# Second expert product: the three-term sum split into a double-width high part and a low part, with a separate side accumulator

A Trainium2 kernel in raw Bass, reviewed for correctness before it was run.

## The reference

~~~python
import numpy as np
import jax
import jax.numpy as jnp
def _softmax(x, axis=-1):
    return jax.nn.softmax(x, axis=axis)
def _gelu(x):
    return jax.nn.gelu(x, approximate=True)
def _silu(x):
    return jax.nn.silu(x)
def _sigmoid(x):
    return jax.nn.sigmoid(x)
def _layernorm(x, axis=-1, eps=1e-05):
    m = jnp.mean(x, axis=axis, keepdims=True)
    v = jnp.var(x, axis=axis, keepdims=True)
    return (x - m) / jnp.sqrt(v + eps)
def _scatter_add(tgt, idx, src, axis=0):
    return tgt.at[idx].add(src)
def _segment_sum(src, seg, n):
    return jax.ops.segment_sum(src, seg, n)
kernel_name = 'mk_seq_postln_d1_jaxref_r4_5e6651'
def setup_inputs(seed: int=0):
    np.random.seed(seed)
    _w = jnp.asarray
    def _L0_attn_setup():
        import math
        import jax, jax.numpy as jnp
        import numpy as np
        B, S, DIM, HEADS = (1, 512, 256, 16)
        HEAD_DIM = DIM // HEADS
        key = jax.random.key(seed)
        ks = jax.random.split(key, 6)
        scale = DIM ** (-0.5)
        x = jax.random.normal(ks[0], (B, S, DIM), jnp.float32)
        wq = jax.random.normal(ks[1], (DIM, DIM), jnp.float32) * scale
        wk = jax.random.normal(ks[2], (DIM, DIM), jnp.float32) * scale
        wv = jax.random.normal(ks[3], (DIM, DIM), jnp.float32) * scale
        wo = jax.random.normal(ks[4], (DIM, DIM), jnp.float32) * scale
        pope_bias = -jax.random.uniform(ks[5], (HEADS, HEAD_DIM), jnp.float32) * 3.0
        return {'x': x, 'wq': wq, 'wk': wk, 'wv': wv, 'wo': wo, 'pope_bias': pope_bias}
    _L0_attn_in = _L0_attn_setup()
    def _L0_ffn_setup():
        import math
        import jax, jax.numpy as jnp
        import numpy as np
        D_MODEL = 256
        D_HIDDEN = 1024
        N_EXPERTS = 8
        TOP_K = 2
        CAPACITY_FACTOR = 1.25
        key = jax.random.key(seed)
        ks = jax.random.split(key, 8)
        s = 0.02
        x = jax.random.normal(ks[0], (4, 512, D_MODEL), dtype=jnp.float32)
        router_w = jax.random.normal(ks[1], (D_MODEL, N_EXPERTS), dtype=jnp.float32) * s
        router_b = jnp.zeros((N_EXPERTS,), dtype=jnp.float32)
        w1 = jax.random.normal(ks[2], (N_EXPERTS, D_MODEL, D_HIDDEN), dtype=jnp.float32) * s
        b1 = jnp.zeros((N_EXPERTS, D_HIDDEN), dtype=jnp.float32)
        w2 = jax.random.normal(ks[3], (N_EXPERTS, D_HIDDEN, D_MODEL), dtype=jnp.float32) * s
        b2 = jnp.zeros((N_EXPERTS, D_MODEL), dtype=jnp.float32)
        return {'x': x, 'router_w': router_w, 'router_b': router_b, 'w1': w1, 'b1': b1, 'w2': w2, 'b2': b2}
    _L0_ffn_in = _L0_ffn_setup()
    _d = {'L0_attn_x': _L0_attn_in['x'], 'L0_attn_wq': _L0_attn_in['wq'], 'L0_attn_wk': _L0_attn_in['wk'], 'L0_attn_wv': _L0_attn_in['wv'], 'L0_attn_wo': _L0_attn_in['wo'], 'L0_attn_pope_bias': _L0_attn_in['pope_bias'], 'L0_ffn_router_w': _L0_ffn_in['router_w'], 'L0_ffn_router_b': _L0_ffn_in['router_b'], 'L0_ffn_w1': _L0_ffn_in['w1'], 'L0_ffn_b1': _L0_ffn_in['b1'], 'L0_ffn_w2': _L0_ffn_in['w2'], 'L0_ffn_b2': _L0_ffn_in['b2']}
    _x0 = _d['L0_attn_x']
    _d['L0_attn_x'] = jax.random.normal(jax.random.fold_in(jax.random.key(seed), 1), (4, 1024, 256), dtype=_x0.dtype)
    del _x0
    return _d
def reference(L0_attn_x, L0_attn_wq, L0_attn_wk, L0_attn_wv, L0_attn_wo, L0_attn_pope_bias, L0_ffn_router_w, L0_ffn_router_b, L0_ffn_w1, L0_ffn_b1, L0_ffn_w2, L0_ffn_b2):
    def _L0_attn_ref(x, wq, wk, wv, wo, pope_bias):
        import math
        import jax, jax.numpy as jnp
        import numpy as np
        B, S, DIM, HEADS = (1, 512, 256, 16)
        HEAD_DIM = DIM // HEADS
        B_, S_, C = x.shape
        H = HEADS
        D = C // H
        q = jnp.einsum('bsc,oc->bso', x, wq).reshape(B_, S_, H, D).transpose(0, 2, 1, 3)
        k = jnp.einsum('bsc,oc->bso', x, wk).reshape(B_, S_, H, D).transpose(0, 2, 1, 3)
        v = jnp.einsum('bsc,oc->bso', x, wv).reshape(B_, S_, H, D).transpose(0, 2, 1, 3)
        inv_freqs = 10000.0 ** (-(jnp.arange(D, dtype=jnp.float32) / D))
        pos = jnp.arange(S_, dtype=jnp.float32)
        freqs = pos[:, None] * inv_freqs[None, :]
        bias = jnp.clip(pope_bias, -2.0 * math.pi, 0.0)
        freqs_with_bias = freqs[None, :, :] + bias[:, None, :]
        q_mag = jax.nn.softplus(q)
        k_mag = jax.nn.softplus(k)
        qp = freqs[None, None, :, :]
        kp = freqs_with_bias[None, :, :, :]
        q_embed = jnp.stack([q_mag * jnp.cos(qp), q_mag * jnp.sin(qp)], axis=-1).reshape(B_, H, S_, 2 * D)
        k_embed = jnp.stack([k_mag * jnp.cos(kp), k_mag * jnp.sin(kp)], axis=-1).reshape(B_, H, S_, 2 * D)
        scores = jnp.einsum('bhsd,bhtd->bhst', q_embed, k_embed) / D ** 0.5
        attn = jax.nn.softmax(scores, axis=-1)
        out = jnp.einsum('bhst,bhtd->bhsd', attn, v)
        out = out.transpose(0, 2, 1, 3).reshape(B_, S_, C)
        return jnp.einsum('bsc,oc->bso', out, wo)
    def _L0_ffn_ref(x, router_w, router_b, w1, b1, w2, b2):
        import math
        import jax, jax.numpy as jnp
        import numpy as np
        D_MODEL = 256
        D_HIDDEN = 1024
        N_EXPERTS = 8
        TOP_K = 2
        CAPACITY_FACTOR = 1.25
        B, T, D = x.shape
        N = B * T
        E = N_EXPERTS
        capacity = max(1, math.ceil(N / E * CAPACITY_FACTOR))
        x_flat = x.reshape(N, D)
        logits = x_flat.astype(jnp.float32) @ router_w + router_b
        gates = jax.nn.softmax(logits, axis=-1)
        _, topk_idx = jax.lax.top_k(gates, TOP_K)
        expert_mask = jax.nn.one_hot(topk_idx, E, dtype=jnp.int32).sum(1)
        pos = jnp.cumsum(expert_mask, axis=0) - 1
        expert_mask = expert_mask * (pos < capacity)
        valid = expert_mask > 0
        pos_c = jnp.where(valid, pos, capacity)
        e_idx = jnp.broadcast_to(jnp.arange(E), (N, E))
        dispatched = x_flat[:, None, :] * valid[:, :, None].astype(x.dtype)
        buf = jnp.zeros((E, capacity + 1, D), x.dtype).at[e_idx.ravel(), pos_c.ravel()].add(dispatched.reshape(N * E, D))
        buf = buf[:, :capacity]
        h = jax.nn.gelu(jnp.einsum('ecd,edh->ech', buf, w1) + b1[:, None, :], approximate=False)
        out = jnp.einsum('ech,ehd->ecd', h, w2) + b2[:, None, :]
        pos_g = jnp.minimum(pos_c, capacity - 1)
        gathered = out[e_idx, pos_g]
        weights = (gates * valid).astype(x.dtype)
        y = jnp.einsum('ned,ne->nd', gathered, weights)
        return y.reshape(B, T, D)
    x = L0_attn_x
    x = _layernorm(x + _L0_attn_ref(x, L0_attn_wq, L0_attn_wk, L0_attn_wv, L0_attn_wo, L0_attn_pope_bias), axis=-1)
    x = _layernorm(x + _L0_ffn_ref(x, L0_ffn_router_w, L0_ffn_router_b, L0_ffn_w1, L0_ffn_b1, L0_ffn_w2, L0_ffn_b2), axis=-1)
    return x
_drawn_inputs = setup_inputs
def setup_inputs(seed=0):
    import zlib
    import numpy as np
    out = dict(_drawn_inputs(seed))
    spreads = {'L0_ffn_router_b': (0.0, 0.473), 'L0_ffn_b1': (0.0, 0.8), 'L0_ffn_b2': (0.0, 0.4)}
    factors = {}
    for name, (base, spread) in spreads.items():
        noise = np.random.default_rng([zlib.crc32(name.encode()), seed]).standard_normal(out[name].shape)
        drawn = base * np.exp(spread * noise) if base else spread * noise
        out[name] = jnp.asarray(drawn.astype(out[name].dtype))
    for name, factor in factors.items():
        out[name] = (out[name] * factor).astype(out[name].dtype)
    return out
~~~

## The kernel before

This version passed the check below.

Parts that the change does not touch are left out, as marked.

~~~python
from contextlib import ExitStack
import concourse.bass as bass
from concourse import mybir
F32 = mybir.dt.float32
F32R = mybir.dt.float32r
BF16 = mybir.dt.bfloat16
I32 = mybir.dt.int32
ALU = mybir.AluOpType
ACT = mybir.ActivationFunctionType
AX = mybir.AxisListType
P = 128
BATCH, SEQ, DIM, HEADS = 4, 1024, 256, 16
HD = DIM // HEADS
EXPERTS, HIDDEN = 8, 1024
TOKENS = BATCH * SEQ
CAP = -(-TOKENS * 5 // (EXPERTS * 4))
SLOTS = EXPERTS * CAP
EPS = 1e-5
PI = 3.1415927410125732
KC = DIM // P
TB = SEQ // P
GH = 4
GROUPS = HEADS // GH
HALF = SEQ // 2
STEPS = 2 * TB
NG = BATCH * GROUPS
NSTEP = NG * STEPS
ROWS = 2 * HD
TERMS = ((0, 0), (0, 1), (1, 0))
BOUND = 60.0
ST = CAP // P
HK = HIDDEN // P
CH = CAP // 2
GATES = DIM
TOKEN = DIM + EXPERTS
WIDE = TOKEN + 1
OOB = 2 * SLOTS
# ... lines 38 to 75 left out
UNITS = [(b, 0, TB) for b in range(BATCH - 1)] + [(BATCH - 1, 0, TB // 2), (BATCH - 1, TB // 2, TB)]
ORDER = [(blk // 2, blk % 2) for blk in range(2 * NG - 4)] + [(NG - 2, 0), (NG - 1, 0), (NG - 2, 1), (NG - 1, 1)]
LOOP = dict(tile=(10, 11, 12, 13, 15, 18, 19, 21), rstd=22, norm=24, exp=27, pairs=(25, 26, 29, 33), top=28,
            place=34)
TAIL = [LOOP] * (BATCH - 1) + [
    dict(tile=(-10, -9, -7, -6), rstd=-4, norm=-4, pairs=(-4, -3), exp=-3, top=-3, place=0),
    dict(place=1)]
def build(nc, x_d, xT_d, wq_d, wk_d, wv_d, wo_d, bias_d, wr_d, br_d, w1_d, b1_d, w2_d, b2_d,
# ... lines 84 to 92 left out
    split_d = nc.dram_tensor("split_scratch", (2, BATCH, 2, HEADS, 2 * HD, SEQ), F32).ap()
    disp_d = nc.dram_tensor("dispatched", (SLOTS, WIDE), F32).ap()
    sum_d = nc.dram_tensor("sum_scratch", (TOKENS + CAP, DIM), F32).ap()
    with ExitStack() as both:
        sb2 = lambda name, shape, dt=F32: both.enter_context(nc.sbuf_tensor(name, shape, dt))
# ... lines 98 to 113 left out
def attention(nc, jobs, soft_at, number, first, last, x_d, xT_d, wq_d, wk_d, wv_d, wo_d, bias_d, wr_d, br_d,
              trig_d, ident_d, tri_d, blocks_d, rev_d, base_d, blank_d, number_d, wop_d, woz_d, w1_d, w2_d,
              split_d, disp_d, sum_d, ident, areas, out):
    with ExitStack() as ctx:
        sb = lambda name, shape, dt=F32: ctx.enter_context(nc.sbuf_tensor(name, shape, dt))
        sem = lambda name: ctx.enter_context(nc.semaphore(name))
# ... lines 120 to 153 left out
        NPB, NSB = 4, 3
# ... lines 155 to 175 left out
        spsum = [ctx.enter_context(nc.psum_tensor(f"spsum{i}", [P, 2, HALF], F32)) for i in range(NSB)]
        opsum = ctx.enter_context(nc.psum_tensor("opsum", [P, HALF], F32))
        misc = ctx.enter_context(nc.psum_tensor("misc", [P, HALF], F32))
# ... lines 179 to 210 left out
        GEN = 2 * GH * TB
        NCONST = 8
# ... lines 213 to 238 left out
        def splits_at(s):
            return softplus_at(s - 1)
        def sums_at(s, part):
            if s in [NSTEP - n * TB + (1, 1, 2)[part] for n in (1, 2)]:
                return s // TB - 1
# ... lines 244 to 272 left out
        def store(eng, c, i):
# ... lines 274 to 277 left out
            for part in range(2):
                eng.dma_start(split_d[qk, b, part, 8 * ct:8 * ct + 8, :, HALF * half:HALF * (half + 1)]
                              .rearrange("h (d t) n -> (h d) t n", t=2),
                              split_of(u)[:, part].bitcast(F32)
                              ).then_inc(s_store[i] if c else s_first[i], 16)
        def write_x1(eng, u, done):
            b, t0, t1 = UNITS[u]
# ... lines 285 to 288 left out
        def _(sp):
# ... lines 290 to 308 left out
            def fill_direct(i):
                qk, cols = i % 2, slice(HALF * (i // 2), HALF * (i // 2 + 1))
                for part, ready in ((0, s_hi), (1, s_split)):
                    sp.wait_ge(ready, i + 1)
                    for t in range(2):
                        sp.dma_start(stacks[0][t:P:2, qk, part, cols].bitcast(F32),
                                     split_of(i)[0:GH * HD, part, t].bitcast(F32)).then_inc(s_direct[i], 16)
            def fill(grp):
                b, h0, par = grp // GROUPS, GH * (grp % GROUPS), grp % 2
# ... lines 318 to 397 left out
        def _(pool):
# ... lines 399 to 424 left out
            def save(u):
                if UNITS[u][0] < BATCH - 1:
                    write_x1(pool, u, s_x1d)
                pool.wait_ge(s_x1, rows_ready[u + 1])
                pool.wait_ge(s_idx, 2 * u + (2 if UNITS[u][0] < BATCH - 1 else 1))
                pool.wait_ge(s_zero, 32)
            def scatter_rows(u, t, k):
                pool.indirect_dma_start(
                    disp_d, bass.IndirectOffsetOnAxis(ap=scatter_idx[:, k, t:t + 1], axis=0),
                    ress[UNITS[u][0] % 2][:, t, :], None, bounds_check=SLOTS - 1,
                    oob_is_err=False).then_inc(s_scat, 16)
            def scatters_at(u, t):
                b, t0, t1 = UNITS[u]
# ... lines 438 to 492 left out
        def _(act):
# ... lines 494 to 537 left out
            def weight_halves():
# ... lines 539 to 542 left out
                act.wait_ge(s_score, 2 * (NSTEP - TB))
                act.copy(w2s[:, 0], raw2).then_inc(s_whi, 1)
            def gates_exp(u):
                _, t0, t1 = UNITS[u]
# ... lines 547 to 580 left out
        def _(pe):
            def begin(job):
# ... lines 583 to 591 left out
                elif kind in ("norms", "count"):
                    pe.wait_ge(s_free, 3 if kind == "norms" else 4)
            def x_loaded(b, half):
                if b:
# ... lines 596 to 598 left out
            def run(job):
# ... lines 600 to 632 left out
                elif kind == "tile":
                    b = UNITS[c][0]
                    pe.wait_ge(s_aT, 16 * GH * (2 * GROUPS * (b + 1) if b < BATCH - 1 else 2 * NG - 2))
                    for k in range(KC):
                        ins = pe.matmul(misc[:, 0:TOKEN], aTs[b % 2][:, k, P * i:P * (i + 1)], woT[:, k, :],
# ... lines 638 to 693 left out
            def row_maxima(grp, s0):
                par = grp % 2
                pe.wait_ge(s_free, sum(len(jobs_at(i)) for i in range(first, s0)))
                filled(pe, grp)
                base = (GEN + 2) * grp
# ... lines 699 to 807 left out
        def _(dve):
# ... lines 809 to 821 left out
            link(dve.scalar_tensor_tensor(ang[:, 2, :], ang[:, 1, :], -1.0, ang[:, 1, :], ALU.mult, ALU.min))
            tell(dve.tensor_scalar(ang[:, 2, :], ang[:, 2, :], PI / 2, None, ALU.add), s_angle)
            link(dve.memset(opsum[:], 0.0))
            dve.wait_ge(s_sin, 1)
            link(dve.tensor_scalar(ang[:, 5, :], ang[:, 3, :], -1.0, None, ALU.mult))
            link(dve.tensor_scalar(ang[:, 4, :], ang[:, 4, :], -1.0, None, ALU.mult))
            def key_angles(ct, cols):
                cosb, sinb, nsinb = ang[:, 4, ct:ct + 1], ang[:, 5, ct:ct + 1], ang[:, 3, ct:ct + 1]
                for t, first_factor in ((0, nsinb), (1, sinb)):
                    link(dve.tensor_scalar(ktrig[:, ct, t, cols], qtrig[:, 1 - t, cols], first_factor, None,
                                           ALU.mult))
                    link(dve.scalar_tensor_tensor(ktrig[:, ct, t, cols], qtrig[:, t, cols], cosb,
                                                  ktrig[:, ct, t, cols], ALU.mult, ALU.add))
            def first_raw(u):
                dve.wait_ge(s_soft, u + 1)
                tell(dve.scalar_tensor_tensor(raw_of(u)[:], bank(("qk", 0, u))[:], 0.0, soft_of(u)[:],
                                              ALU.max, ALU.add), s_raw)
                dve.sem_inc(s_free, 1)
                counts[s_free.name] = counts.get(s_free.name, 0) + 1
            def first_product(u):
                qk, half = u % 2, u // 2
                table = ktrig[:, 0] if qk else qtrig
                tell(dve.tensor_tensor(embs[u % 2][:], raw_of(u)[:].unsqueeze(1).to_broadcast((P, 2, HALF)),
                                       table[:, :, HALF * half:HALF * (half + 1)], ALU.mult), s_emb)
            def first_rest(u):
                if u % 2:
                    tell(dve.tensor_copy(split_of(u)[:, 0], embs[u % 2][:]), s_hi)
                else:
                    dve.wait_ge(s_hi, u + 1)
                    counts[s_hi.name] = u + 1
                tell(dve.tensor_tensor(split_of(u)[:, 1], embs[u % 2][:], split_of(u)[:, 0].bitcast(F32),
                                       ALU.subtract), s_split)
            def centre():
                dve.wait_ge(s_mean, 1)
                tell(dve.scalar_tensor_tensor(wv[:, :, DIM:], banks[6][:, 0:EXPERTS].unsqueeze(1).to_broadcast(
                    (P, KC, EXPERTS)), -1.0 / DIM, wr[:], ALU.mult, ALU.add), s_centred)
            def first_batch():
                dve.wait_ge(s_trig[0], 16)
# ... lines 860 to 881 left out
            def split_unit(c, i):
                u = 4 * c + i
                raw, soft = raws[u % 2], softs[u % 2]
                dve.wait_ge(s_soft, u + 1)
                tell(dve.scalar_tensor_tensor(raw[:], raw[:], 0.0, soft[:], ALU.max, ALU.add), s_raw)
                encode(c, i)
            def encode(c, i):
                ct, qk, half = c % KC, i % 2, i // 2
                u = 4 * c + i
                raw = raw_of(u)
                table, emb = qtrig if qk == 0 else ktrig[:, ct], embs[u % 2]
                if u >= 2:
                    dve.wait_ge(s_split, u - 1)
# ... lines 895 to 901 left out
            def read_out(job):
# ... lines 903 to 931 left out
                elif kind == "tile":
                    b, t0, t1 = UNITS[c]
                    res = ress[b % 2]
                    if i == t0:
                        dve.wait_ge(s_res, 16 * (b + 1))
                    link(dve.tensor_tensor(rt[:, 2, i], misc[:, DIM:TOKEN], xlog[:, b % 2, i], ALU.add))
                    tell(dve.tensor_tensor(res[:, i, 0:DIM], misc[:, 0:DIM], res[:, i, 0:DIM], ALU.add), s_free)
                    link(dve.bn_stats(stats[:, i, :], res[:, i, 0:DIM]))
                    link(dve.bn_aggr(mv[:, i, :], stats[:, i, :]))
# ... lines 941 to 945 left out
            def tell_variances(T):
                link(dve.tensor_scalar(lnt[:, 0, 1, T], mv[:, T, 1], 1 + EPS, EPS * EPS, ALU.mult, ALU.add))
                tell(dve.tensor_scalar(lnt[:, 0, 0, T], mv[:, T, 1], EPS, None, ALU.add), s_var)
            def second_scale(b):
                link(dve.tensor_tensor(again[:, b], lnt[:, 4, 1], lnt[:, 0, 0], ALU.mult))
# ... lines 951 to 953 left out
            def logits(t0, t1):
                T, n = slice(t0, t1), t1 - t0
                link(dve.tensor_tensor(rt[:, 0, T], rt[:, 2, T], wide(lnt[:, 4, 0, T], n), ALU.mult))
                link(dve.tensor_tensor(rt[:, 0, T], rt[:, 0, T],
                                       br[:].unsqueeze(1).to_broadcast((P, n, EXPERTS)), ALU.add))
                link(dve.tensor_reduce(rs[:, 0, T], rt[:, 0, T], AX.X, ALU.max))
                tell(dve.tensor_tensor(rt[:, 1, T], rt[:, 0, T], wide(rs[:, 0, T], n), ALU.subtract),
# ... lines 961 to 971 left out
            def last_unit():
                u = len(UNITS) - 1
                b, t0, t1 = UNITS[u]
                T = slice(t0, t1)
                link(dve.tensor_copy(ress[b % 2][:, T, TOKEN], token_no[:, TB * b + t0:TB * b + t1]))
                for t in range(t0, t1):
                    dve.wait_ge(s_last, t - t0 + 1)
                    link(dve.bn_stats(stats[:, t, :], last_bank(t)[:, 0:DIM]))
                    link(dve.bn_aggr(mv[:, t, :], stats[:, t, :]))
                    link(dve.tensor_tensor(rt[:, 2, t], last_bank(t)[:, DIM:TOKEN], xlog[:, b % 2, t], ALU.add))
                tell_variances(T)
                dve.wait_ge(s_rstd, u + 1)
# ... lines 984 to 1005 left out
            def top_two(u):
# ... lines 1007 to 1009 left out
                for k in range(2):
                    pick = rt[:, 4 + k, T]
                    if k == 0:
                        link(dve.scalar_tensor_tensor(rt[:, 7, T], below, 0.0, rev[:, T], ALU.is_equal, ALU.mult))
                    else:
                        link(dve.tensor_reduce(rs[:, 4, T], rt[:, 3, T], AX.X, ALU.max))
                        link(dve.tensor_tensor(rt[:, 7, T], rt[:, 3, T], wide(rs[:, 4, T], n), ALU.is_equal))
# ... lines 1017 to 1019 left out
                    if k == 0:
                        link(dve.scalar_tensor_tensor(rt[:, 3, T], pick, -1e30, below, ALU.mult, ALU.add))
                tell(dve.tensor_tensor(mask[:, T], rt[:, 4, T], rt[:, 5, T], ALU.add), s_mask)
            def slots(u, pos):
                b, t0, t1 = UNITS[u]
                T, n = slice(t0, t1), t1 - t0
                dve.wait_ge(s_gexp, u + 1)
                link(dve.tensor_reduce(rs[:, 1, T], rt[:, 0, T], AX.X, ALU.add))
                link(dve.reciprocal(rs[:, 2, T], rs[:, 1, T]))
                link(dve.tensor_tensor(ress[b % 2][:, T, GATES:GATES + EXPERTS], rt[:, 0, T], wide(rs[:, 2, T], n),
                                       ALU.mult))
                link(dve.tensor_scalar(rt[:, 8, T], pos, float(CAP), float(OOB), ALU.is_gt, ALU.mult))
                tell(dve.tensor_tensor(rt[:, 9, T], pos, slot_base[:, T], ALU.add), s_free)
                link(dve.tensor_tensor(rt[:, 9, T], rt[:, 9, T], rt[:, 8, T], ALU.add))
                if t0 == 0 and b:
                    dve.wait_ge(s_scat, 16 * 2 * TB * b)
                for k in range(2):
                    link(dve.tensor_tensor(rt[:, 10 + k, T], rt[:, 4 + k, T], rt[:, 9, T], ALU.mult))
                    with nc.allow_low_precision(reason="whole numbers below 2 ** 24: exact"):
                        tell(dve.tensor_reduce(scatter_idx[:, k, T], rt[:, 10 + k, T], AX.X, ALU.add), s_idx)
                if u < len(UNITS) - 1:
                    with nc.allow_low_precision(reason="counts of tiles, below 256: exact"):
                        link(dve.tensor_reduce(rs[:, 6, 0:EXPERTS], mask[:, T].rearrange("p t e -> p e t"),
                                               AX.X, ALU.add))
                        link(dve.tensor_tensor(before[:], before[:], rs[:, 6, 0:EXPERTS], ALU.add))
            def read_outputs(blk):
                dve.wait_ge(s_pv, TB * (blk + 1))
                if blk:
                    dve.wait_ge(s_norm, blk)
                tell(dve.tensor_copy(oraw[:], opsum[:]), s_ofree)
            def sums(part):
                if part == 0:
                    link(dve.stream_shuffle(oden[:], oraw[:], [HD] * 32))
                    return
                half = oden[:, HALF // 2 * (part - 1):HALF // 2 * part]
                tell(dve.reciprocal(half, half), s_sums)
            def general_maxima(grp):
# ... lines 1057 to 1072 left out
            for s in range(last + 1):
# ... lines 1074 to 1089 left out
                if s == 3:
                    key_angles(1, slice(0, SEQ))
                for part in range(3):
                    if sums_at(s, part) is not None:
                        sums(part)
                if (u := tail_at(s, "norm")) is not None:
                    norm(u)
# ... lines 1097 to 1100 left out
            second_scale(BATCH - 1)
            for n, (raw_w, parts_w) in enumerate(((raw1, w1s), (raw2, w2s))):
                dve.wait_ge(s_whi, n + 1)
                rows = raw_w.shape[1] // 2
                for part in (slice(0, rows), slice(rows, 2 * rows)):
                    dve.tensor_tensor(parts_w[:, 1, part], raw_w[:, part], parts_w[:, 0, part].bitcast(F32),
                                      ALU.subtract)
def idle_products(pe, bank, square, count):
    for _ in range(count):
        pe.matmul(bank, square[:], square[:], start=True, stop=True)
def newton(dve, link, lnt):
    link(dve.tensor_tensor(lnt[:, 3], lnt[:, 2], lnt[:, 2], ALU.mult))
    link(dve.tensor_tensor(lnt[:, 3], lnt[:, 3], lnt[:, 0], ALU.mult))
    link(dve.tensor_scalar(lnt[:, 3], lnt[:, 3], -0.5, 1.5, ALU.mult, ALU.add))
    link(dve.tensor_tensor(lnt[:, 4], lnt[:, 2], lnt[:, 3], ALU.mult))
def experts(nc, w1_d, b1_d, w2_d, b2_d, tile_d, disp_d, sum_d, ident, areas, out):
    with ExitStack() as ctx:
        sb = lambda name, shape, dt=F32: ctx.enter_context(nc.sbuf_tensor(name, shape, dt))
        sem = lambda name: ctx.enter_context(nc.semaphore(name))
        raw1, raw2, w1s_0, w2s_0 = weight_views(areas)
        w1s = [w1s_0, sb("w1s", [P, 2, KC, HIDDEN], F32R)[:]]
        w2s = [w2s_0, sb("w2s", [P, 2, HK, DIM], F32R)[:]]
        b1 = sb("b1", [P, EXPERTS, HK])
        b2 = sb("b2", [P, EXPERTS, DIM])
        tile_no = sb("tile_no", [P, ST])
        both_rows = sb("rows", [P, 2 * ST * WIDE])
        rows = [both_rows[:, ST * WIDE * i:ST * WIDE * (i + 1)].rearrange("p (t d) -> p t d", t=ST)
                for i in range(2)]
        gate = [sb(f"gate{i}", [P, ST]) for i in range(2)]
        extra = sb("extra", [P, ST])
        add_idx = [sb(f"add_idx{i}", [P, ST], I32) for i in range(3)]
        xe = [sb(f"xe{i}", [P, 2, KC, CAP], F32R) for i in range(2)]
        NH = 3
        hraw = [sb(f"hraw{i}", [P, CAP]) for i in range(NH)]
        hid = sb("hid", [P, 2 * HK * CAP], F32R)
        hids = hid[:].rearrange("p (s k n) -> p s k n", s=2, k=HK)
        others = sb("others", [P, ST, DIM])
        eo = [sb(f"eo{i}", [P, ST, DIM]) for i in range(2)]
        stats = sb("stats2", [P, ST, 6])
        mv = [sb(f"mv2_{i}", [P, ST, 2]) for i in range(2)]
        lnt = [sb(f"lnt2_{i}", [P, 6, ST]) for i in range(2)]
        rows_out = out.rearrange("b s d -> (b s) d")
        LAST = EXPERTS - 1
        hp = [ctx.enter_context(nc.psum_tensor(f"hp{i}", [P, 2, HALF], F32)) for i in range(2)]
        yp = [ctx.enter_context(nc.psum_tensor(f"yp{i}", [P, HALF], F32)) for i in range(2)]
        tp = [ctx.enter_context(nc.psum_tensor(f"tp{i}", [P, HALF], F32)) for i in range(2)]
        s_b1, s_bias, s_tile = sem("s_b1"), sem("s_bias2"), sem("s_tile")
        s_w1, s_w1hi, s_w1lo = sem("s_w1"), sem("s_w1hi"), sem("s_w1lo")
        s_w2, s_w2hi, s_w2lo = sem("s_w2"), sem("s_w2hi"), sem("s_w2lo")
        s_rows = [sem(f"s_rows{i}") for i in range(2)]
        s_first = [sem(f"s_first_rows{t}") for t in range(ST)]
        s_turn, s_xhi, s_turned = sem("s_turn"), sem("s_xhi"), sem("s_turned")
        s_h, s_gelu, s_hhi, s_hid = sem("s_h"), sem("s_gelu"), sem("s_hhi"), sem("s_hid")
        s_y, s_z, s_index = sem("s_y"), sem("s_z"), sem("s_index")
        s_gather = [sem(f"s_gather{t}") for t in range(ST)]
        s_sum, s_out = sem("s_sum"), sem("s_out")
        s_var, s_rstd, s_shift, s_final = sem("s_var2"), sem("s_rstd2"), sem("s_shift"), sem("s_final")
        s_chain, s_actchain = sem("s_chain2"), sem("s_actchain2")
        block = ctx.enter_context(nc.Block())
        @block.sync
        def _(sp):
            def load_rows(e):
                if e >= 2:
                    sp.wait_ge(s_index, e - 1)
                sp.dma_start(rows[e % 2], disp_d[e * CAP:(e + 1) * CAP].rearrange("(t p) d -> p t d", p=P)
                             ).then_inc(s_rows[e % 2], 16)
            def load_weights(e):
                if e >= 2:
                    sp.wait_ge(s_w1lo, KC * (e - 1))
                sp.dma_start(raw1, w1_d[e].rearrange("(k p) n -> p k n", p=P)).then_inc(s_w1, 16)
                if e >= 2:
                    sp.wait_ge(s_w2lo, KC * (e - 1))
                sp.dma_start(raw2, w2_d[e].rearrange("(k p) n -> p k n", p=P)).then_inc(s_w2, 16)
            for t in range(ST):
                sp.dma_start(rows[0][:, t], disp_d[P * t:P * (t + 1)]).then_inc(s_first[t], 16)
            sp.dma_start(b1[:], b1_d).then_inc(s_b1, 16)
            sp.dma_start(tile_no[:], tile_d).then_inc(s_tile, 16)
            load_rows(1)
            load_weights(1)
            sp.dma_start(b2[:].rearrange("p e d -> p (e d)"), b2_d.to_broadcast((P, EXPERTS * DIM))
                         ).then_inc(s_bias, 16)
            for e in range(2, EXPERTS):
                load_rows(e)
                load_weights(e)
        @block.gpsimd
        def _(pool):
            def gather_sums(e, t):
                pool.indirect_dma_start(
                    others[:, t, :], None, sum_d,
                    bass.IndirectOffsetOnAxis(ap=add_idx[e % 3][:, t:t + 1], axis=0),
                    bounds_check=TOKENS + CAP - 1).then_inc(s_gather[t], 16)
# ... lines 1192 to 1196 left out
            def store_outputs(e, t):
# ... lines 1198 to 1200 left out
                pool.indirect_dma_start(
                    rows_out, bass.IndirectOffsetOnAxis(ap=add_idx[e % 3][:, t:t + 1], axis=0),
                    eo[e % 2][:, t, :], None, bounds_check=TOKENS - 1, oob_is_err=False).then_inc(s_out, 16)
            for e in range(EXPERTS):
                if e:
                    store_sums(e - 1, ST - 1)
                if e >= 2:
                    pool.wait_ge(s_h, HK * e + 2)
                    store_outputs(e - 2, 3)
                pool.wait_ge(s_index, e + 1)
# ... lines 1211 to 1213 left out
                for t in range(ST):
                    pool.wait_ge(s_h, HK * e + 3 + t)
                    gather_sums(e, t)
                if e >= 2:
                    pool.wait_ge(s_h, HK * (e + 1))
                    store_outputs(e - 2, 4)
                for t in range(ST - 1):
                    if e < LAST:
                        store_sums(e, t)
                    if e and t:
                        store_outputs(e - 1, t - 1)
            for t in range(ST - 2, ST):
                store_outputs(LAST - 1, t)
            for t in range(ST):
                store_outputs(LAST, t)
            pool.wait_ge(s_out, 16 * ST * EXPERTS)
        @block.tensor
        def _(pe):
            def turn(e, t):
                n = ST * e + t
                if e:
                    pe.wait_ge(s_rows[e % 2], 16 * ((e + 1) // 2))
                else:
                    pe.wait_ge(s_first[t], 16)
                if n >= 2:
                    pe.wait_ge(s_turned, n - 1)
                for k in range(KC):
                    ins = pe.transpose(tp[n % 2][:, P * k:P * (k + 1)],
                                       rows[e % 2][:, t, P * k:P * (k + 1)], ident[:])
                ins.then_inc(s_turn, 1)
            def outputs(e, t, first, end):
                n = ST * e + t
                if first == 0 and n >= 2:
                    pe.wait_ge(s_z, n - 1)
                for m in range(first, end):
                    if t == 0:
                        pe.wait_ge(s_hid, HK * e + m + 1)
                    for i, (a, b) in enumerate(TERMS):
                        ins = pe.matmul(yp[n % 2][:, 0:DIM], hids[:, a, m, P * t:P * (t + 1)],
                                        w2s[e % 2][:, b, m, :], start=m == 0 and i == 0,
                                        stop=m == HK - 1 and i == 2)
                if end == HK:
                    ins.then_inc(s_y, 1)
            idle_products(pe, yp[1][:, 0:P], ident, 8)
            for t in range(ST):
                turn(0, t)
            for e in range(EXPERTS):
                if e:
                    pe.wait_ge(s_w1lo, KC * e)
                for m in range(HK):
                    n = HK * e + m
                    if n >= 2:
                        pe.wait_ge(s_gelu, n - 1)
                    for h in range(2):
                        if m == 0:
                            pe.wait_ge(s_turned, ST * e + -(-CH * (h + 1) // P))
                        for k in range(KC):
                            for i, (a, b) in enumerate(TERMS):
                                ins = pe.matmul(hp[n % 2][:, h, 0:CH],
                                                w1s[e % 2][:, b, k, P * m:P * (m + 1)],
                                                xe[e % 2][:, a, k, CH * h:CH * (h + 1)],
                                                start=k == 0 and i == 0, stop=k == KC - 1 and i == 2)
                    ins.then_inc(s_h, 1)
                if e:
                    pe.wait_ge(s_w2lo, KC * e)
                for t, first, end in ((0, 0, HK - 1), (1, 0, HK // 2), (0, HK - 1, HK), (1, HK // 2, HK),
                                      *((t, 0, HK) for t in range(2, ST))):
                    if first == 0 and e + 1 < EXPERTS:
                        turn(e + 1, t)
                    outputs(e, t, first, end)
        @block.scalar
        def _(act):
            def first_half(e):
                act.wait_ge(s_w1, 16 * e)
                if e >= 2:
                    act.wait_ge(s_h, HK * (e - 1))
                act.copy(w1s[e % 2][:, 0], raw1).then_inc(s_w1hi, 1)
            def second_half(e):
                act.wait_ge(s_w2, 16 * e)
                if e >= 2:
                    act.wait_ge(s_y, ST * (e - 1))
                act.copy(w2s[e % 2][:, 0], raw2).then_inc(s_w2hi, 1)
            def turned_high(e, t):
                n = ST * e + t
                if t == 0 and e >= 2:
                    act.wait_ge(s_h, HK * (e - 1))
                act.wait_ge(s_turn, n + 1)
                act.copy(xe[e % 2][:, 0, :, P * t:P * (t + 1)],
                         tp[n % 2][:, 0:DIM].rearrange("p (k n) -> p k n", k=KC)).then_inc(s_xhi, 1)
            def rstd_guess(n, e, T):
                act.wait_ge(s_var, n + 1)
                act.activation(lnt[e % 2][:, 1, T], lnt[e % 2][:, 0, T], ACT.Ln).then_inc(s_actchain, 1)
                act.wait_ge(s_actchain, n + 1)
                act.activation(lnt[e % 2][:, 2, T], lnt[e % 2][:, 1, T], ACT.Exp, scale=-0.5).then_inc(s_rstd, 1)
            def normalise(n, e, tiles):
                act.wait_ge(s_shift, n + 1)
                if e < LAST:
                    act.wait_ge(s_sum, 16 * ST * (e + 1))
                for t in tiles:
                    act.activation(eo[e % 2][:, t, :], eo[e % 2][:, t, :], ACT.Identity,
# ... lines 1314 to 1317 left out
            for e in range(EXPERTS):
                for m in range(HK):
                    n = HK * e + m
                    act.wait_ge(s_h, n + 1)
                    if n >= NH:
# ... lines 1323 to 1327 left out
                    act.wait_ge(s_gelu, n + 1)
                    act.copy(hids[:, 0, m], hraw[n % NH][:]).then_inc(s_hhi, 1)
                if e:
                    act.preload_act_table_set("natural_log_exp_and_others")
# ... lines 1332 to 1349 left out
        def _(dve):
# ... lines 1351 to 1355 left out
            def turned(e, t):
                n = ST * e + t
                if t == 0 and e >= 2:
                    dve.wait_ge(s_h, HK * (e - 1))
                dve.wait_ge(s_turn, n + 1)
                src = tp[n % 2][:, 0:DIM].rearrange("p (k n) -> p k n", k=KC)
# ... lines 1362 to 1365 left out
                dve.tensor_tensor(lo, src, hi.bitcast(F32), ALU.subtract).then_inc(s_turned, 1)
            def remainder(e, t):
                k = t % KC
                if t < KC:
# ... lines 1370 to 1372 left out
                elif t < 2 * KC:
                    part = slice(HK // KC * k, HK // KC * (k + 1))
                    dve.wait_ge(s_w2hi, e)
                    dve.tensor_tensor(w2s[e % 2][:, 1, part], raw2[:, part],
                                      w2s[e % 2][:, 0, part].bitcast(F32), ALU.subtract
                                      ).then_inc(s_w2lo, 1)
            def index(e):
                if e:
                    dve.wait_ge(s_rows[e % 2], 16 * ((e + 1) // 2))
                else:
                    dve.wait_ge(s_tile, 16)
                    for t in range(ST):
                        dve.wait_ge(s_first[t], 16)
                token = rows[e % 2][:, :, TOKEN]
                if e >= 3:
                    dve.wait_ge(s_out, 16 * ST * (e - 2))
                link(dve.tensor_copy(gate[e % 2][:], rows[e % 2][:, :, GATES + e]))
                link(dve.scalar_tensor_tensor(extra[:], token, float(TOKENS), tile_no[:],
                                              ALU.is_ge, ALU.mult))
                dve.tensor_tensor(add_idx[e % 3][:], extra[:], token, ALU.add).then_inc(s_index, 1)
                dve.wait_ge(s_index, e + 1)
            def variance(e, t):
                link(dve.bn_stats(stats[:, t, :], eo[e % 2][:, t, :]))
                link(dve.bn_aggr(mv[e % 2][:, t, :], stats[:, t, :]))
            def tell_variances(n, e, T):
                dve.tensor_scalar(lnt[e % 2][:, 0, T], mv[e % 2][:, T, 1], EPS, None, ALU.add).then_inc(s_var, 1)
                dve.wait_ge(s_var, n + 1)
            def scale_and_shift(n, e, T):
                dve.wait_ge(s_rstd, n + 1)
                newton(dve, link, lnt[e % 2][:, :, T])
                dve.scalar_tensor_tensor(lnt[e % 2][:, 5, T], mv[e % 2][:, T, 0], -1.0, lnt[e % 2][:, 4, T],
                                         ALU.mult, ALU.mult).then_inc(s_shift, 1)
            def prepare(e, t):
                n, g = ST * e + t, gate[e % 2][:, t:t + 1]
                if n == 0:
                    dve.wait_ge(s_bias, 16)
                dve.wait_ge(s_gather[t], 16 * (e + 1))
                link(dve.scalar_tensor_tensor(others[:, t, :], b2[:, e, :], g, others[:, t, :], ALU.mult, ALU.add))
            def add_own(e, t):
                n, g = ST * e + t, gate[e % 2][:, t:t + 1]
                if t == 0 and e >= 2:
                    dve.wait_ge(s_out, 16 * ST * (e - 1))
                dve.wait_ge(s_y, n + 1)
                dve.scalar_tensor_tensor(eo[e % 2][:, t, :], yp[n % 2][:, 0:DIM], g, others[:, t, :],
                                         ALU.mult, ALU.add).then_inc(s_z, 1)
                dve.wait_ge(s_z, n + 1)
            for t in range(ST):
                turned(0, t)
            for e in range(EXPERTS):
                for m in range(HK):
                    n = HK * e + m
                    dve.wait_ge(s_hhi, n + 1)
                    if m == 0 and e:
                        dve.wait_ge(s_y, ST * e)
                    dve.tensor_tensor(hids[:, 1, m], hraw[n % NH][:], hids[:, 0, m].bitcast(F32),
                                      ALU.subtract).then_inc(s_hid, 1)
                    if m == 1:
                        index(e)
                    if e and 2 <= m < 2 + ST:
                        variance(e - 1, m - 2)
                if e:
                    tell_variances(e - 1, e - 1, slice(0, ST))
                for t in range(ST):
                    if e + 1 < EXPERTS and t >= 2:
                        turned(e + 1, t)
                    prepare(e, t)
                    if e and t == 0:
                        scale_and_shift(e - 1, e - 1, slice(0, ST))
                    if e == LAST and t:
                        scale_and_shift(LAST + t - 1, e, slice(t - 1, t))
                    add_own(e, t)
                    if e + 1 < EXPERTS:
                        if t < 2:
                            turned(e + 1, t)
                        if t:
                            remainder(e + 1, t - 1)
                    if e == LAST:
                        variance(e, t)
                        tell_variances(LAST + t, e, slice(t, t + 1))
            scale_and_shift(LAST + ST - 1, LAST, slice(ST - 1, ST))
def kernel(L0_attn_x, L0_attn_wq, L0_attn_wk, L0_attn_wv, L0_attn_wo, L0_attn_pope_bias,
           L0_ffn_router_w, L0_ffn_router_b, L0_ffn_w1, L0_ffn_b1, L0_ffn_w2, L0_ffn_b2):
    import numpy as np
    import concourse.bacc as bacc
    from concourse.bass_utils import run_bass_kernel_spmd
    def parts(a):
        a = np.asarray(a)
        return np.ascontiguousarray(a.reshape(-1, P, a.shape[1]).transpose(1, 0, 2))
    x = np.asarray(L0_attn_x)
    pos = np.arange(SEQ, dtype=np.float32)
    inv = (10000.0 ** -(np.arange(HD) / HD)).astype(np.float32)
    angle = (pos[None, :] * inv[:, None]).astype(np.float32).astype(np.float64)
    trig = np.stack([np.cos(angle), np.sin(angle)], axis=1).astype(np.float32)
    e = np.arange(EXPERTS, dtype=np.float32)
    last = np.zeros((GH, ROWS, DIM), np.float32)
    last[:, :HD] = np.asarray(L0_attn_wo).T[-GH * HD:].reshape(GH, HD, DIM)
    last = last.reshape(P, DIM)
    arrays = {
        "x": np.ascontiguousarray(x.reshape(BATCH, TB, P, DIM).transpose(0, 2, 1, 3)),
        "xT": np.ascontiguousarray(x.reshape(BATCH, SEQ, KC, P).transpose(0, 3, 2, 1)),
        "wq": parts(np.asarray(L0_attn_wq).T),
        "wk": parts(np.asarray(L0_attn_wk).T),
        "wv": parts(np.asarray(L0_attn_wv).T),
        "wo": parts(np.asarray(L0_attn_wo).T),
        "bias": np.ascontiguousarray(np.asarray(L0_attn_pope_bias).reshape(KC, P).T),
        "wr": parts(L0_ffn_router_w),
        "br": np.asarray(L0_ffn_router_b).reshape(1, EXPERTS),
        "w1": np.ascontiguousarray(L0_ffn_w1),
        "b1": np.ascontiguousarray(np.asarray(L0_ffn_b1).reshape(EXPERTS, HK, P).transpose(2, 0, 1)),
        "w2": np.ascontiguousarray(L0_ffn_w2),
        "b2": np.ascontiguousarray(np.asarray(L0_ffn_b2).reshape(1, EXPERTS * DIM)),
        "trig": np.ascontiguousarray(np.tile(trig, (P // HD, 1, 1))),
# ... lines 1485 to 1487 left out
        "rev": np.tile(EXPERTS - e, (P, TB)).astype(np.float32),
        "base": np.tile(e * CAP - 1, (P, TB)).astype(np.float32),
# ... lines 1490 to 1493 left out
        "tile": np.tile(P * np.arange(ST, dtype=np.float32), (P, 1)),
    }
    nc = bacc.Bacc("TRN2", target_bir_lowering=False, num_devices=1)
    args = [nc.dram_tensor(f"in_{n}", a.shape, mybir.dt.from_np(a.dtype), kind="ExternalInput").ap()
            for n, a in arrays.items()]
    out = nc.dram_tensor("out", (BATCH, SEQ, DIM), F32, kind="ExternalOutput").ap()
# ... lines 1500 to 1503 left out
~~~

## The change

The second expert matmul multiplies the hidden activations by `w2` in three split-precision terms, which cost three 256-column matmuls per chunk. The new version streams both halves of `w2` against the high half of the hidden values in one 512-column matmul. That fills both halves of a `yp` tile, so each stationary load serves more columns and the high part can start on `s_hhi`, before the low halves exist. The vector engine folds the upper half into `others` once `s_yside` reports it complete, while the tensor engine finishes the low part, and one weight remainder moves to the last tile to keep the vector queue short.

~~~diff
--- before.py
+++ after.py
@@ -1150,8 +1150,9 @@
         s_rows = [sem(f"s_rows{i}") for i in range(2)]
         s_first = [sem(f"s_first_rows{t}") for t in range(ST)]
         s_turn, s_xhi, s_turned = sem("s_turn"), sem("s_xhi"), sem("s_turned")
         s_h, s_gelu, s_hhi, s_hid = sem("s_h"), sem("s_gelu"), sem("s_hhi"), sem("s_hid")
+        s_yside = sem("s_yside")
         s_y, s_z, s_index = sem("s_y"), sem("s_z"), sem("s_index")
         s_gather = [sem(f"s_gather{t}") for t in range(ST)]
         s_sum, s_out = sem("s_sum"), sem("s_out")
         s_var, s_rstd, s_shift, s_final = sem("s_var2"), sem("s_rstd2"), sem("s_shift"), sem("s_final")
@@ -1240,19 +1241,27 @@
                 for k in range(KC):
                     ins = pe.transpose(tp[n % 2][:, P * k:P * (k + 1)],
                                        rows[e % 2][:, t, P * k:P * (k + 1)], ident[:])
                 ins.then_inc(s_turn, 1)
-            def outputs(e, t, first, end):
+            def high_part(e, t, first, end):
                 n = ST * e + t
                 if first == 0 and n >= 2:
                     pe.wait_ge(s_z, n - 1)
                 for m in range(first, end):
                     if t == 0:
+                        pe.wait_ge(s_hhi, HK * e + m + 1)
+                    ins = pe.matmul(yp[n % 2][:].rearrange("p (s d) -> p s d", s=2),
+                                    hids[:, 0, m, P * t:P * (t + 1)], w2s[e % 2][:, :, m, :],
+                                    start=m == 0, stop=False)
+                if end == HK:
+                    ins.then_inc(s_yside, 1)
+            def low_part(e, t, first, end):
+                n = ST * e + t
+                for m in range(first, end):
+                    if t == 0:
                         pe.wait_ge(s_hid, HK * e + m + 1)
-                    for i, (a, b) in enumerate(TERMS):
-                        ins = pe.matmul(yp[n % 2][:, 0:DIM], hids[:, a, m, P * t:P * (t + 1)],
-                                        w2s[e % 2][:, b, m, :], start=m == 0 and i == 0,
-                                        stop=m == HK - 1 and i == 2)
+                    ins = pe.matmul(yp[n % 2][:, 0:DIM], hids[:, 1, m, P * t:P * (t + 1)],
+                                    w2s[e % 2][:, 0, m, :], start=False, stop=m == HK - 1)
                 if end == HK:
                     ins.then_inc(s_y, 1)
             idle_products(pe, yp[1][:, 0:P], ident, 8)
             for t in range(ST):
@@ -1275,13 +1284,22 @@
                                                 start=k == 0 and i == 0, stop=k == KC - 1 and i == 2)
                     ins.then_inc(s_h, 1)
                 if e:
                     pe.wait_ge(s_w2lo, KC * e)
-                for t, first, end in ((0, 0, HK - 1), (1, 0, HK // 2), (0, HK - 1, HK), (1, HK // 2, HK),
-                                      *((t, 0, HK) for t in range(2, ST))):
-                    if first == 0 and e + 1 < EXPERTS:
+                for t in range(ST):
+                    if e + 1 < EXPERTS and t != 1:
                         turn(e + 1, t)
-                    outputs(e, t, first, end)
+                    if t == 0:
+                        high_part(e, 0, 0, HK - 1)
+                        low_part(e, 0, 0, HK - 1)
+                        if e + 1 < EXPERTS:
+                            turn(e + 1, 1)
+                        high_part(e, 1, 0, HK // 2)
+                        high_part(e, 0, HK - 1, HK)
+                        low_part(e, 0, HK - 1, HK)
+                    else:
+                        high_part(e, t, HK // 2 if t == 1 else 0, HK)
+                        low_part(e, t, 0, HK)
         @block.scalar
         def _(act):
             def first_half(e):
                 act.wait_ge(s_w1, 16 * e)
@@ -1411,8 +1429,11 @@
             def add_own(e, t):
                 n, g = ST * e + t, gate[e % 2][:, t:t + 1]
                 if t == 0 and e >= 2:
                     dve.wait_ge(s_out, 16 * ST * (e - 1))
+                dve.wait_ge(s_yside, n + 1)
+                link(dve.scalar_tensor_tensor(others[:, t, :], yp[n % 2][:, DIM:2 * DIM], g, others[:, t, :],
+                                              ALU.mult, ALU.add))
                 dve.wait_ge(s_y, n + 1)
                 dve.scalar_tensor_tensor(eo[e % 2][:, t, :], yp[n % 2][:, 0:DIM], g, others[:, t, :],
                                          ALU.mult, ALU.add).then_inc(s_z, 1)
                 dve.wait_ge(s_z, n + 1)
@@ -1443,10 +1464,10 @@
                     add_own(e, t)
                     if e + 1 < EXPERTS:
                         if t < 2:
                             turned(e + 1, t)
-                        if t:
-                            remainder(e + 1, t - 1)
+                        for part in ((), (0,), (1,), (), (2, 3))[t]:
+                            remainder(e + 1, part)
                     if e == LAST:
                         variance(e, t)
                         tell_variances(LAST + t, e, slice(t, t + 1))
             scale_and_shift(LAST + ST - 1, LAST, slice(ST - 1, ST))
~~~

## The check

The check is the build for the chip, then a run in the instruction-level simulator with its race detector on. The run must end, and the outputs must be finite and agree with the reference within bounds. The ways it can end:

A. it passes
B. a data race: two accesses to the same memory (SBUF, PSUM or DRAM) that nothing orders, a PSUM bank conflict among them
C. a semaphore race: a wait that different increments can meet, or an increment or clear that is not ordered with a wait and can change what the wait sees
D. deadlock or hang: instructions wait on each other for ever, whether the build finds the cycle, the simulator stops, or the run times out
E. NaN or inf turns up in an output or on the way
F. wrong values: finite, but they differ from the reference by more than the check allows
G. a read of memory that was never written or still holds another tile's data, or an access out of bounds
H. the build refuses the kernel: no space, an operand or instruction that the hardware rules do not allow, or a check of the builder such as low-precision accumulation
I. the chip stops the program with an error

## The review, before the run

**The `yp` banks (most risk).** `yp[i]` is `[P, HALF]` in F32, which is 512 × 4 B = 2 KiB, exactly one bank. Before the change only columns 0–255 were used. The single reader, `add_own`, waited on `s_y`, so all writes to the bank were complete before it read.

Now `high_part` fills all 512 columns and raises `s_yside` on its m = 7 matmul. `low_part` then keeps writing `yp[n % 2][:, 0:DIM]`. `add_own` does `dve.wait_ge(s_yside, n + 1)` and reads `yp[n % 2][:, DIM:2 * DIM]`. The columns are disjoint, but the bank and all four quadrants are the same.

Nothing orders that read with the low matmuls. The tensor engine's wait on the vector engine that guards this tile's bank is `s_z`, at tile n + 2. The vector engine's `s_y` wait comes only after the side read.

- Tile 0: one low matmul (m = 7) follows `s_yside`.
- Tiles 1 to 4: all eight low matmuls follow it.

Eight matmuls of 256 columns take roughly 0.85 µs warm. A 256-element PSUM read on the vector engine takes about 0.4 µs and starts as soon as `s_yside` arrives. The overlap is the aim of the split, not a rare case.

The Trainium skill's PSUM page states that two engines on one bank and quadrant at once collide even at disjoint columns, and that the guard must be per bank. The visible neighbours respect this: `hp` and `tp` alternate whole banks, and `misc` is released through `s_free` after its last read. Waiting on `s_y` before both reads would close the hole, as would a separate bank for the side sum.

**Accumulation bits.** `start=m == 0` clears the whole bank, and the 512-column write sets every column. The low matmuls use `start=False` on set bits, so they add. On tile 0, low m = 0–6 run before high m = 7, which is harmless. No matmul that writes the upper half has a `stop`. The same page gives `last_mm` no hardware effect, so only a stricter builder or simulator rule could object.

**Reuse of `yp`.** `high_part` waits for `s_z >= n - 1`, which covers tile n − 2. `s_z` is raised by the second vector read, after the linked first one. Safe.

**Counts.** `s_yside` gets one increment per tile in tile order, 40 in all, against waits of n + 1. `s_y` still gets one per tile. `s_hhi` reaches 64, and the waits are `HK * e + m + 1`. Tile 1 reads only hidden chunks that tile 0 has already waited for, in both parts. Safe.

**Deadlock.** `turn(e + 1, 1)` needs `s_turned >= 5(e + 1)`, all of expert e's turns. `turn(e + 1, 2)` needs `turned(e + 1, 0)`, which follows `add_own(e, 0)`, and that waits on the tensor engine only for tile 0's `s_yside` and `s_y`, issued earlier. Tiles 3 and 4 follow the same pattern. Moving `remainder(e + 1, 2)` to t = 4 only delays it, and the consumer waits on `s_w2lo` at the next expert. No cycle found.

**`hids` and `w2s`.** `s_y` still follows the last read of both operands, because matmuls complete in order. The waits in `second_half` and on `hids[:, 1]` therefore still hold. Writes to `hids[:, 0]` for the next expert come after `s_h`, behind all earlier tensor work.

**`others`.** The new update is in place and linked before the final read. `s_z` still marks the last use.

**Shapes and rules.** `w2s[e % 2][:, :, m, :]` is `[P, 2, 256]` and matches the output view. 512 columns fit one bank. The vector op has one PSUM tensor input, and its start partitions agree.

**Numerics.** The same three terms are summed. The high·low term is scaled by the gate separately, which changes only rounding.

**Least trust:** the read of `yp[n % 2][:, DIM:2 * DIM]` under `s_yside`, while `low_part` writes the same bank.

Chances: A 29, B 62, C 1, D 2, E 1, F 2, G 1, H 2, I 0.

Forecast: B.

## The result

The version failed with a data race.

~~~text
PsumBankConflict: PSUM bank conflict (core 0): DVE READ(yp0) and the earlier PE WRITE(yp0) both use PSUM bank 4, partitions 0-31, and nothing orders them: the earlier instruction is PE instruction #4581 and engine DVE is only synchronized with PE instructions through #4580. Two engines may not access one 2048-byte PSUM bank within the same 32-partition quadrant at the same time, reads included and whether or not their bytes overlap (here partitions 0-127 on PE and 0-127 on DVE): the bank is one single-ported RAM per partition and the hardware does not arbitrate. On trn2 the NEFF runs to completion and NRT reports TRAINIUM_NC_ERROR_TYPE_PSUM_COLLISION (NRT_EXEC_COMPLETED_WITH_ERR, code 1004), a colliding read can return corrupted data and a colliding Activation or DVE write is mostly dropped; measured for every pairing of a PE write, an Activation read or write and a DVE read or write in one block, clean across quadrants and across banks. Order the two with a semaphore wait, or put them on different banks. (neuron-cc's scheduler fences such pairs, in a pass concourse does not run; Tile serializes the accesses to each PSUM bank.)
Prior Instruction I-24584 :  PE Matmult wait:S[s_hid]>=8 out=[dt.float32@yp0_set:[[512, 128], [1, 256]]] in=[dt.float32r@area_q_set+1792:[[4096, 128], [1, 256]], dt.float32r@hid_set+9600:[[10240, 128], [1, 128]]] start_tensor_calc=False stop_tensor_calc=True tile_size=(128, 128) tile_position=(0, 0)  update:S[s_y]++1
Current Instruction I-26910 : DVE TensorScalarPtr wait:S[s_yside]>=1 out=[dt.float32@others_set:[[1280, 128], [1, 256]]] in=[dt.float32@yp0_set+256:[[512, 128], [1, 256]], dt.float32@gate0_set:[[5, 128], [1, 1]], dt.float32@others_set:[[1280, 128], [1, 256]]] op0=AluOpType.mult reverse0=False op1=AluOpType.add reverse1=False apply_transpose=False is_tensor_scalar_addr=False is_scalar_tensor_tensor=True is_tensor_tensor_scan=False negate_second_output=False  update:S[s_chain2]++1
~~~

## The repair

A later version passed the same check. Against the failing version:

~~~diff
--- before.py
+++ after.py
@@ -1145,19 +1145,18 @@
         yp = [ctx.enter_context(nc.psum_tensor(f"yp{i}", [P, HALF], F32)) for i in range(2)]
         tp = [ctx.enter_context(nc.psum_tensor(f"tp{i}", [P, HALF], F32)) for i in range(2)]
         s_b1, s_bias, s_tile = sem("s_b1"), sem("s_bias2"), sem("s_tile")
         s_w1, s_w1hi, s_w1lo = sem("s_w1"), sem("s_w1hi"), sem("s_w1lo")
         s_w2, s_w2hi, s_w2lo = sem("s_w2"), sem("s_w2hi"), sem("s_w2lo")
         s_rows = [sem(f"s_rows{i}") for i in range(2)]
         s_first = [sem(f"s_first_rows{t}") for t in range(ST)]
         s_turn, s_xhi, s_turned = sem("s_turn"), sem("s_xhi"), sem("s_turned")
         s_h, s_gelu, s_hhi, s_hid = sem("s_h"), sem("s_gelu"), sem("s_hhi"), sem("s_hid")
-        s_yside = sem("s_yside")
         s_y, s_z, s_index = sem("s_y"), sem("s_z"), sem("s_index")
         s_gather = [sem(f"s_gather{t}") for t in range(ST)]
         s_sum, s_out = sem("s_sum"), sem("s_out")
         s_var, s_rstd, s_shift, s_final = sem("s_var2"), sem("s_rstd2"), sem("s_shift"), sem("s_final")
         s_chain, s_actchain = sem("s_chain2"), sem("s_actchain2")
         block = ctx.enter_context(nc.Block())
         @block.sync
         def _(sp):
             def load_rows(e):
@@ -1243,23 +1242,21 @@
                                        rows[e % 2][:, t, P * k:P * (k + 1)], ident[:])
                 ins.then_inc(s_turn, 1)
             def high_part(e, t, first, end):
                 n = ST * e + t
                 if first == 0 and n >= 2:
                     pe.wait_ge(s_z, n - 1)
                 for m in range(first, end):
                     if t == 0:
                         pe.wait_ge(s_hhi, HK * e + m + 1)
-                    ins = pe.matmul(yp[n % 2][:].rearrange("p (s d) -> p s d", s=2),
-                                    hids[:, 0, m, P * t:P * (t + 1)], w2s[e % 2][:, :, m, :],
-                                    start=m == 0, stop=False)
-                if end == HK:
-                    ins.then_inc(s_yside, 1)
+                    pe.matmul(yp[n % 2][:].rearrange("p (s d) -> p s d", s=2),
+                              hids[:, 0, m, P * t:P * (t + 1)], w2s[e % 2][:, :, m, :],
+                              start=m == 0, stop=False)
             def low_part(e, t, first, end):
                 n = ST * e + t
                 for m in range(first, end):
                     if t == 0:
                         pe.wait_ge(s_hid, HK * e + m + 1)
                     ins = pe.matmul(yp[n % 2][:, 0:DIM], hids[:, 1, m, P * t:P * (t + 1)],
                                     w2s[e % 2][:, 0, m, :], start=False, stop=m == HK - 1)
                 if end == HK:
                     ins.then_inc(s_y, 1)
@@ -1424,22 +1421,21 @@
                 n, g = ST * e + t, gate[e % 2][:, t:t + 1]
                 if n == 0:
                     dve.wait_ge(s_bias, 16)
                 dve.wait_ge(s_gather[t], 16 * (e + 1))
                 link(dve.scalar_tensor_tensor(others[:, t, :], b2[:, e, :], g, others[:, t, :], ALU.mult, ALU.add))
             def add_own(e, t):
                 n, g = ST * e + t, gate[e % 2][:, t:t + 1]
                 if t == 0 and e >= 2:
                     dve.wait_ge(s_out, 16 * ST * (e - 1))
-                dve.wait_ge(s_yside, n + 1)
+                dve.wait_ge(s_y, n + 1)
                 link(dve.scalar_tensor_tensor(others[:, t, :], yp[n % 2][:, DIM:2 * DIM], g, others[:, t, :],
                                               ALU.mult, ALU.add))
-                dve.wait_ge(s_y, n + 1)
                 dve.scalar_tensor_tensor(eo[e % 2][:, t, :], yp[n % 2][:, 0:DIM], g, others[:, t, :],
                                          ALU.mult, ALU.add).then_inc(s_z, 1)
                 dve.wait_ge(s_z, n + 1)
             for t in range(ST):
                 turned(0, t)
             for e in range(EXPERTS):
                 for m in range(HK):
                     n = HK * e + m
                     dve.wait_ge(s_hhi, n + 1)
~~~

## Which parts matter

Each of these was run through the same check:

- only the part of the repair at lines 1252 to 1256 (from `ins = pe.matmul(yp[n % 2][:].rearrange("p (s d) -> p s d", s=2),`) of the failing version: deadlocked ("DeadlockException: Deadlock detected! / simulate(): machine quiescent with 45 timeline(s) still parked — deadlock: /   core 0 I-23872: parked on SemWait { wait: SyncWait { sync_type: semaphore, id: 187, ant_name: Some("s_w1lo"), wait_mode: sem_ge_imm, wait_value: Some(2), wait_reg: None }, receive_overhead_ns: 0 }")
- only the part of the repair at lines 1433 to 1436 (from `dve.wait_ge(s_yside, n + 1)`) of the failing version: passed the check

## Why

**The fault.** `yp[i]` is `[P, HALF]` in F32, 512 × 4 B = 2048 B, which is one whole PSUM bank. `high_part` fills all 512 columns and raises `s_yside` on its last matmul. `low_part` then goes on writing columns 0–255 of the same bank and raises `s_y` at its end. Between its waits on the two signals, `add_own` reads the upper half:

`dve.wait_ge(s_yside, n + 1)`, then a read of `yp[n % 2][:, DIM:2 * DIM]`, and only after that `dve.wait_ge(s_y, n + 1)`.

The columns are disjoint, but the bank and all four quadrants are shared. `s_yside` orders the read after the tile's last high matmul and what the tensor queue holds before it, but not after the low matmuls that follow.

**The message, counted out.** With CAP = 640, `hids[:, 1, 7, 0:128]` starts at (8 + 7) × 640 = 9600. `w2s[0][:, 0, 7, :]` starts at 7 × 256 = 1792. The prior instruction has both offsets, waits for `s_hid` ≥ 8 and updates `s_y`. It is therefore the m = 7 matmul of `low_part` for e = 0, t = 0.

The current instruction waits for `s_yside` ≥ 1 and reads yp0+256. It is the side read of `add_own(0, 0)`.

In the tensor queue, `high_part(e, 0, HK - 1, HK)` raises `s_yside` to 1, and `low_part(e, 0, HK - 1, HK)` follows directly. That fits "only synchronized with PE instructions through #4580" against the conflicting #4581. The tool stopped at this first tile. Tiles 1 to 4 of each expert run the same code with eight low matmuls after `s_yside`, but no report for them is shown.

**What cures it.** The repair in `add_own` moves `dve.wait_ge(s_y, n + 1)` ahead of both reads. `s_y` is raised by the tile's last low matmul, so every write to the bank for that tile precedes both reads. The next writer is `high_part` of tile n + 2. It waits for `s_z` ≥ n + 1, and `s_z` is raised by the second read. The bank is now ordered on both sides, so this is a real cure. Applied alone (lines 1433 to 1436), it passed the check.

**What has nothing to do with it.** Removing the `s_yside` increment in `high_part` and the semaphore itself is tidying. The run that kept the increment and changed only `add_own` shows that a semaphore no longer waited on did no harm in the check.

Taking only the `high_part` edit removes the sole increment of `s_yside` and leaves the wait, so that version deadlocks. In code order, the vector engine reaches `add_own(0, 0)` at t = 0 and waits there for ever. Its `remainder(1, 0)` comes later, at t = 1. `sp.wait_ge(s_w1lo, KC * (e - 1))` in `load_weights(2)` asks for 2, which those remainders would supply. So the sync engine waits for the vector engine.

The printed `s_w1lo` wait for 2 fits that place. Its number, I-23872, is lower than tile 0's I-24584, while the tensor engine's own wait for 2 comes after tile 0 in code. That the `remainder` calls for parts 0 and 1 raise `s_w1lo` is inferred, since that body is left out.

The double-width matmul, the order of high and low parts and the moved remainder are all still there in the passing version.

**Not settled.** No run shows what the lost overlap costs in time. Giving the side sum its own bank was not run. By the declared shapes, `hp`, `yp` and `tp` already take 4 + 2 + 2 = 8 banks.

## On a chip

By the Trainium skill's PSUM page this would do harm on a trn2 chip wherever the two accesses overlap in time. A TensorE write against a VectorE read in one bank and quadrant at once, even at disjoint columns, raises `PSUM_COLLISION` (status 1004), and the colliding read mostly returns wrong data, which would enter `others`. The tool message names the same error and says that a colliding read can return corrupted data; whether the two accesses really overlap in time was not run on a chip.

## The review in hindsight

The forecast was right, and it named the exact read and writer. The deciding step was to ask what orders the upper-half read against the low matmuls: "Nothing orders that read with the low matmuls." It listed two candidates, `s_z` at tile n + 2 and the later `s_y` wait, found that neither comes in time, and applied the rule per bank rather than per column. Its list entry "Tile 0: one low matmul (m = 7) follows `s_yside`" is the very pair the tool printed. Its suggestion, "Waiting on `s_y` before both reads would close the hole", is the repair that passed on its own.

One weak point is the timing argument. The estimate of about 0.85 µs rests on figures measured for bf16 matmuls, while these operands are float32r. It was also not needed: the message objects to a missing order, "nothing orders them", and the pair it caught has a single low matmul. Leaving 29 on a pass was generous once no ordering line had been found.

## What to carry to other kernels

When a change widens a PSUM tile so that two results share one 2 KiB bank, and adds an earlier signal for one of them, look for matmuls still to come in that bank after the signal. Disjoint columns do not help: the Trainium skill's PSUM page asks for the guard per bank and quadrant. Make the reader wait for the tile's last write to the bank, and check that the bank's next writer waits for the last read. When dropping a semaphore, deal with its waits together with its increment and keep the order those waits gave: removing the increment alone deadlocked here, and the repair put the `s_y` wait in place of the `s_yside` wait.
